# A change to a kernel

A Trainium2 kernel in raw Bass. Each change is traced through the code before it is run; then its result is given, and at the end why.

## The inputs

From the reference program:

~~~python
kernel_name = 'mk_vit_tower_postln_d2_tok_img768_r4_66b065'
~~~

The reference program's inputs, by name, type and shape:

~~~text
x: float32 [32, 3, 84, 84]
L0_tok_conv_w: float32 [192, 3, 16, 16]
L0_tok_conv_b: float32 [192]
L0_tok_pos_table: float32 [1024, 192]
L0_attn_Wq: float32 [192, 48]
L0_attn_Wkv: float32 [192, 384]
L0_attn_Wproj: float32 [192, 192]
L0_attn_bproj: float32 [192]
L0_ffn_Wg: float32 [192, 8]
L0_ffn_W1: float32 [8, 192, 768]
L0_ffn_b1: float32 [8, 768]
L0_ffn_W2: float32 [8, 768, 192]
L0_ffn_b2: float32 [8, 192]
L1_attn_Wq: float32 [192, 384]
L1_attn_Wk: float32 [192, 384]
L1_attn_Wv: float32 [192, 192]
L1_attn_lambda_p: float32 [12, 1, 1]
L1_attn_Wo: float32 [192, 192]
L1_attn_bo: float32 [192]
L1_ffn_Wg: float32 [8, 192]
L1_ffn_bg: float32 [8]
L1_ffn_Wqkv: float32 [576, 192]
L1_ffn_bqkv: float32 [576]
L1_ffn_Wproj: float32 [192, 192]
L1_ffn_bproj: float32 [192]
L1_ffn_A: float32 [8, 16, 192]
L1_ffn_ba: float32 [8, 16]
L1_ffn_Bm: float32 [8, 576, 16]
L1_ffn_bb: float32 [8, 576]
~~~

## The kernel

This version passes the check below. Parts that the changes do not touch are left out, as marked.

~~~python
from contextlib import ExitStack
import concourse.bass as bass
from concourse import mybir
F32 = mybir.dt.float32
F32R = mybir.dt.float32r
BF16 = mybir.dt.bfloat16
I32 = mybir.dt.int32
ALU = mybir.AluOpType
ACT = mybir.ActivationFunctionType
AX = mybir.AxisListType
B, CIN, IMG, PATCH = 32, 3, 84, 16
SIDE = 32
NB = IMG // PATCH
N = NB * NB
T = B * N
C = 192
CA, CB = 128, C - 128
# ... lines 18 to 22 left out
IG = 4
G = B // IG
GT = IG * N
HALF = T // 2
# ... lines 27 to 37 left out
H0, D0 = 8, 24
HG0 = H0 // 2
CH = HG0 * D0
KV = 2 * C
WC = 256
# ... lines 43 to 47 left out
MOEC = [("tri", 128), ("every", 128), ("iota128", 128), ("ids", 3 * PICKS), ("thr", THR), ("before", (E + 1) * E), ("over", E),
        ("iota_blk", NBLK), ("spare_row", NBLK)]
EXACT = 3 * 128 + 3 * PICKS
W0A = [("wkv0", KV), ("wq0", 128), ("wp0", 2 * C), ("wg0", E)]
W0B = [("wkv0", KV), ("wq0", 128), ("wg0", E), ("b2", C)]
# ... lines 53 to 57 left out
def view(ap, dims):
    return bass.AP(tensor=ap.tensor, offset=ap.offset, ap=[list(ap.ap[0])] + [list(d) for d in dims])
def build(nc, io):
    with ExitStack() as ctx:
        def sb(name, shape, dt=F32, scope=ctx):
            return scope.enter_context(nc.sbuf_tensor(name, shape, dt))
        def sem(name):
            return ctx.enter_context(nc.semaphore(name))
        ps = ctx.enter_context(nc.psum_tensor("ps", [128, 8, 512], F32))
# ... lines 67 to 69 left out
        def col(pack, cols, name, r0=0, r1=None):
            at = 0
            for n, width in cols:
                if n == name:
                    return pack[r0:r1 if r1 else pack.shape[0], at:at + width]
                at += width
# ... lines 76 to 82 left out
        thresholds, before, over_base = (col(moec, MOEC, n) for n in ("thr", "before", "over"))
# ... lines 84 to 101 left out
        x_tok = sb("x_tok", [128, TT, C])
        h_tok = sb("h_tok", [128, TT, C])
        stats = sb("stats", [128, TT, 6])
        mv = sb("mv", [128, TT, 2])
        veps = sb("veps", [128, TT])
        rstd = sb("rstd", [128, TT])
        xa = sb("xa", [CA, TP])
        xb = sb("xb", [CB + 1, TP])
        xpa = sb("xpa", [CA, 32 * B])
        xpb = sb("xpb", [104, 32 * B])
        gate_w = sb("gate_w", [128, 8, G, E])
# ... lines 113 to 126 stand in the diff
        early.close()
        late = ExitStack()
        v_bd = sb("v_bd", [128, B, 3, 64], scope=late)
        p1 = sb("p1", [128, 2, 3, HQ, 32], scope=late)
        ob = sb("ob", [CB + 1, T], scope=late)
        hwT = sb("hwT", [128, 32 * B], scope=late)
        with ExitStack() as moe:
            sb("below_wqk", [128, 2624], scope=moe)
            wqk_hi = sb("wqk_hi", [128, 4 * C], F32R, scope=moe)
            wqk_lo = sb("wqk_lo", [128, 4 * C], F32R, scope=moe)
# ... lines 137 to 147 left out
        with ExitStack() as first:
# ... lines 149 to 151 left out
            wkv_hi = sb("wkv_hi", [128, 2, KV], F32R, scope=first)
            wkv_lo = sb("wkv_lo", [128, 2, KV], F32R, scope=first)
# ... lines 154 to 191 left out
        v_f = sb("v_f", [128, G, C])
        hw_tok = sb("hw_tok", [128, G, 128])
# ... lines 194 to 206 left out
        pool_set = sem("pool_set")
        vbd_zero = sem("vbd_zero")
        warm_set, pos_in = sem("warm_set"), sem("pos_in")
        pos_ready = sem("pos_ready")
        pat_high, pat_low = sem("pat_high"), sem("pat_low")
        chunk_done, conv_done = sem("chunk_done"), sem("conv_done")
        tail_copied, tail_summed = sem("tail_copied"), sem("tail_summed")
        x0_done = sem("x0_done")
        x0_high, x0_low, x0_tails = sem("x0_high"), sem("x0_low"), sem("x0_tails")
        wkv_high, wkv_low = sem("wkv_high"), sem("wkv_low")
# ... lines 217 to 223 stand in the diff
        s0_shifted, s0_exp = sem("s0_shifted"), sem("s0_exp")
        inv_ready, a0_ready, a0_last = sem("inv_ready"), sem("a0_ready"), sem("a0_last")
        a0T_ready, a0T_done = sem("a0T_ready"), sem("a0T_done")
        o0_ready, o0_act, o0_dve = sem("o0_ready"), sem("o0_act"), sem("o0_dve")
        proj_ready = sem("proj_ready")
        summed = sem("summed")
        veps_ready, rstd_ready = sem("veps_ready"), sem("rstd_ready")
        x_ready = sem("x_ready")
        dve_chain = sem("dve_chain")
        x_cast, x_split, x_twice = sem("x_cast"), sem("x_split"), sem("x_twice")
# ... lines 234 to 262 left out
        def spread(dst, src, j):
            whole = 512 // N
            cut = 512 - whole * N
            if j == 0:
                return [(view(dst[:, 0:1], [[32, whole], [1, N]]), view(src[:, 0:1], [[N, whole], [1, N]])),
                        (dst[:, 32 * whole:32 * whole + cut], src[:, whole * N:512])]
            rest = N - cut
            return [(dst[:, 32 * whole + cut:32 * whole + N], src[:, 0:rest]),
                    (view(dst[:, 32 * (whole + 1):32 * (whole + 1) + 1], [[32, B - whole - 1], [1, N]]),
                     view(src[:, rest:rest + 1], [[N, B - whole - 1], [1, N]]))]
        def dense(x):
            return x.rearrange("p (b n) -> p b n", n=N)
        def unpadded(x):
            return view(x[:, 0:1], [[32, B], [1, N]])
# ... lines 277 to 283 left out
        def images(x, n):
            return view(x[:, 32 * HALF_IMG * n:32 * HALF_IMG * n + 1], [[32, HALF_IMG], [1, N]])
# ... lines 286 to 294 left out
            return j + sum(b < j for b in B2_AFTER)
        Y_ENDS = {y_uses(j): (ys_done, j + 1) for j in range(NBLK)} | {y_uses(j) + 1: (b2_done, p + 1) for j, p in B2_AFTER.items()}
        def queries_out(quad, n):
            par, a = quad // 2, quad % 2
            rr = slice(32 * quad, 32 * quad + 32)
            return (q0[rr, par, a, 8 * n:8 * n + 8, :],
                    view(ps[rr, 6 + n, N * par:N * par + 1], [[2 * N, 8], [1, N]]))
        def slotted(x, n):
            return view(x[:, 16 * B * n:16 * B * n + 1], [[32, B // 2], [1, N]])
# ... lines 304 to 310 stand in the diff
                n0 = (rr - 2 * h * N) % 4
                count = len(range(n0, 2 * N, 4))
                src = ps[32 * h:32 * h + D0, O0_BANK[half], n0:n0 + 1]
                at = 2 * HALF * half + (2 * h * N + n0) // 4
                dst = o0[32 * rr:32 * rr + D0, at:at + 1]
                pairs.append((view(dst, [[16 * N, 2], [2 * N, B // 4], [1, count]]),
                              view(src, [[512, 2], [2 * N, B // 4], [4, count]])))
# ... lines 318 to 325 stand in the diff
        def _(sp):
            def load(dst, src, s):
                sp.dma_start(dst, src).then_inc(s, 16)
                return 16
            for k in range(KCH):
                load(pat[:, k, :], io["pat"][128 * k:128 * k + 128, :], patch_in[k])
                if k == 1:
                    load(pos_t[:, :, :], io["pos_t"].rearrange("p (s n) -> p s n", s=2), pos_in)
            load(w0a[:, :], io["w0a"], w0_in)
# ... lines 335 to 347 left out
            for p in range(PAIRS):
# ... lines 349 to 351 left out
                load(io["x_rows"][128 * t0:128 * t0 + n * (t1 - t0), :].rearrange("(t p) c -> p t c", p=n), x_tok[0:n, t0:t1, :], rows_out)
# ... lines 353 to 360 left out
            for p in range(PAIRS):
                t0, t1 = 2 * p, min(2 * p + 2, TT)
                n = rows(t0)
                for k in range(TOPK):
                    r0 = T * k + 128 * t0
                    load(y2[0:n, t0:t1, k, :], io["y_rows"][r0:r0 + n * (t1 - t0), :].rearrange("(t p) c -> p t c", p=n), y2_in[p])
            for t in range(TT):
                sp.wait_ge(x_ready, 3 * TT + t + 1)
                load(io["out"][128 * t:128 * t + rows(t), :], x_tok[0:rows(t), t, :], out_sent)
            sp.wait_ge(out_sent, 16 * TT)
        @block.gpsimd
        def _(pool):
            count = {}
            def fill(ap, value, s):
                pool.memset(ap, value).then_inc(s, 1)
                count[s] = count.get(s, 0) + 1
                pool.wait_ge(s, count[s])
            fill(xpb[:, :], 0.0, pool_set)
            fill(xpb[CB:CB + 1, :], 1.0, pool_set)
# ... lines 380 to 386 stand in the diff
            fill(xa[:, T:TP], 0.0, pool_set)
            fill(xb[0:CB, T:TP], 0.0, pool_set)
            fill(mv[:, :, :], 1.0, pool_set)
            fill(neg_half[:, :], -0.5, pool_set)
            fill(xb[CB:CB + 1, :], 1.0, pool_set)
            pool.wait_ge(wkv_high, 3)
            pool.tensor_tensor(wkv_lo[:, 0, :], wkv0a, wkv_hi[:, 0, :].bitcast(F32), ALU.subtract).then_inc(wkv_low, 1)
            pool.wait_ge(wkv_low, 1)
            pool.tensor_tensor(wkv_lo[0:CB, 1, :], wkv0b, wkv_hi[0:CB, 1, :].bitcast(F32), ALU.subtract).then_inc(wkv_low, 1)
            pool.wait_ge(wkv_low, 2)
            pool.tensor_tensor(wkv_lo[CB:128, 1, :], wkv0b, wkv_hi[0:CB, 1, :].bitcast(F32), ALU.subtract).then_inc(wkv_low, 1)
            pool.wait_ge(wkv_low, 3)
            def low_first(n):
                pool.wait_ge(x0_done, 2 * n + 2)
                pool.wait_ge(x0_high, 2 * n + 2)
                pool.tensor_tensor(slotted(x0_tail[CB:128], n), dense_half(xpb[0:CB], n), slotted(x0_tail[0:CB], n).bitcast(F32), ALU.subtract).then_inc(x0_tails, 1)
# ... lines 403 to 405 left out
            for r in range(3):
                pool.wait_ge(inv_ready, r + 1)
                wait(pool, a0T_ready, r - 1)
                for gg in range(2):
                    out, part, inv = weighted0(r, gg)
                    ins = pool.tensor_tensor(out, part, inv, ALU.mult)
                ins.then_inc(a0_ready, 1)
                pool.wait_ge(a0_ready, r + 1)
            def rsqrt(layer):
                for pair in range(PAIRS):
                    ts = slice(2 * pair, min(2 * pair + 2, TT))
# ... lines 417 to 420 left out
            fill(xgb[CB:CB + 1, :, :], 1.0, vbd_zero)
            pool.wait_ge(proj_ready, TT)
            fill(v_bd[:, :, :, :], 0.0, vbd_zero)
            fill(p1[:, :, :, :, N:32], 0.0, vbd_zero)
            fill(ob[CB:CB + 1, :], 1.0, vbd_zero)
            fill(hwT[:, :], 0.0, vbd_zero)
            fill(lam[:, :, :, :], 1.0, vbd_zero)
            fill(xpa[:, :], 0.0, vbd_zero)
            fill(xpb[0:CB, :], 0.0, vbd_zero)
            def split_wqk():
                pool.wait_ge(wqk_cast, 2)
                pool.tensor_tensor(wqk_lo[:, :], wqk1a, wqk_hi[:, :].bitcast(F32), ALU.subtract).then_inc(wqk_split, 1)
                pool.wait_ge(wqk_split, 1)
                pool.tensor_tensor(wqk_tail[CB:128, :], wqk1b, wqk_tail[0:CB, :].bitcast(F32), ALU.subtract).then_inc(wqk_split, 1)
# ... lines 435 to 456 left out
            fill(qT[:, :, :, HALF:HALF + 8], 0.0, vbd_zero)
            fill(xt_lo[CB:128, :].bitcast(F32), 0.0, vbd_zero)
            rsqrt(1)
            def low_parts(n):
# ... lines 461 to 465 left out
                pool.tensor_tensor(tokens(x_lo, n), images(xpa, n), tokens(x_hi, n).bitcast(F32), ALU.subtract).then_inc(x_split, 1)
                pool.wait_ge(x_cast, 3 * n + 2)
                pool.tensor_tensor(tokens(xt_lo[0:CB], n), images(xpb[0:CB], n), tokens(xt_hi[0:CB], n).bitcast(F32), ALU.subtract).then_inc(x_split, 1)
            def place_values(call, n, first, last):
                pool.wait_ge(v_flat, 4 * call + 2 * n + 2)
                if call:
                    pool.wait_ge(o1_ready, G)
                pool.wait_ge(x_split, 2 * n + 2)
                for k in range(first, last):
                    i, h = k // HQ, k % HQ
                    src = view(v_f[32 * i:32 * i + 32, 4 * n, 16 * h:16 * h + 1], [[C, 4], [64, 3], [1, 16]])
                    dst = view(v_bd[32 * h:32 * h + 32, 4 * n * IG + i, 0, 16 * h:16 * h + 1], [[IG * C, 4], [64, 3], [1, 16]])
# ... lines 478 to 493 left out
            add_sets(2)
            pool.wait_ge(p1_ready, 3)
            place_values(0, 1, 4, 10)
            add_sets(3)
            pool.wait_ge(p1_ready, 4)
            place_values(0, 1, 10, 16)
            for g in range(4, G):
                add_sets(g)
            rsqrt(2)
# ... lines 503 to 509 stand in the diff
        @block.tensor
        def _(pe):
            def keep_busy(bank, n, width=128):
                for _ in range(n):
                    pe.matmul(ps[:, bank, 0:width], ident, w1a[:, 0:width] if width > 128 else ident, start=True, stop=True)
            def to_channels(layer, first, tiles):
                for t in tiles:
                    n = rows(t)
                    at = 128 * (t % 4)
# ... lines 519 to 527 left out
                    pe.transpose(ps[:, first + t // 4, at:at + n], x_tok[0:n, t, 0:CA], ident[0:n, 0:n])
                    pe.transpose(ps[0:CB, first + 2 + t // 4, at:at + n], x_tok[0:n, t, CA:C], ident[0:n, 0:n]).then_inc(xT_ready, 1)
# ... lines 530 to 534 left out
            for k in range(KCH):
                hi, lo = pat_hi[:, k % 2, :], pat_lo[:, k % 2, :]
                first, final = k == 0, k == KCH - 1
                for n in range(2):
                    tok = slice(WC + HALF * n, WC + HALF * n + HALF)
                    pe.wait_ge(pat_high, 3 * k + n + 2)
                    pe.matmul(ps[:, n, 0:HALF], hi[:, 0:CA], hi[:, tok], start=first, stop=False)
                pe.wait_ge(pat_low, 4 * k + 2)
                for n in range(2):
                    tok = slice(WC + HALF * n, WC + HALF * n + HALF)
                    pe.matmul(ps[:, n, 0:HALF], lo[:, 0:CA], hi[:, tok], start=False, stop=False)
                    pe.matmul(ps[:, 2 + n, 0:HALF], hi[:, CA:WC], hi[:, tok], start=first, stop=False)
                for n in range(2):
                    tok = slice(CA + HALF * n, CA + HALF * n + HALF)
                    pe.wait_ge(pat_low, 4 * k + n + 3)
                    pe.matmul(ps[:, n, 0:HALF], hi[:, 0:CA], lo[:, tok], start=False, stop=final)
                    mm = pe.matmul(ps[:, 2 + n, 0:HALF], hi[:, CA:WC], lo[:, tok], start=False, stop=final)
# ... lines 552 to 555 left out
            def queries(n):
                tok = slice(HALF * n, HALF * n + HALF)
                pe.wait_ge(x0_done, 2 * n + 2)
                pe.matmul(ps[:, 6 + n, 0:HALF], wq0a, xpa[:, tok], start=True, stop=False)
                pe.matmul(ps[:, 6 + n, 0:HALF], wq0b, xpb[0:CB + 1, tok], start=False, stop=True).then_inc(q0_ready, 1)
            def keys_values(g):
                out = ps[:, 4 + g % 2, 0:KV]
                if g == 0:
                    pe.wait_ge(wkv_low, 3)
                if g % 4 == 0:
# ... lines 566 to 571 stand in the diff
                    pe.wait_ge(x0_low, g // 4 + 1)
                pe.matmul(out, padded(x0_lo, g), wkv_hi[:, 0, :], start=False, stop=False)
                if g % 4 == 0:
                    pe.wait_ge(x0_tails, g // 4 + 1)
                pe.matmul(out, padded(x0_tail, g), wkv_hi[:, 1, :], start=False, stop=False)
# ... lines 577 to 590 stand in the diff
                    pe.wait_ge(a0_ready, r + 1)
# ... lines 592 to 597 stand in the diff
                                      a0[:, r % 2, j // 2, 2 * (j % 2):2 * (j % 2) + 2, :, :], ident)
                mm.then_inc(a0T_ready, 1)
            def by_queries(r):
                pe.wait_ge(a0T_done, r + 1)
                if r == 0:
                    pe.wait_ge(q0_act, 2)
                    pe.wait_ge(q0_dve, 2)
                if r == 2:
                    pe.wait_ge(s0_shifted, 4)
                for j in range(4):
# ... lines 608 to 611 left out
            def residual(t):
                n, cols = rows(t), slice(128 * t, 128 * t + rows(t))
                out = tok_bank(2, t)
                pe.matmul(out[:, 0:CA], xpa[:, cols], ident, start=(t % 2 == 0), stop=False, skip_group_check=True)
                pe.matmul(out[:, CA:C], xpb[0:CB + 1, cols], ident[0:CB + 1, 0:CB], start=False, stop=False, skip_group_check=True)
            def project0(t):
                n = rows(t)
                for s in range(2):
                    mm = pe.matmul(tok_bank(2, t), view(o0[:, 256 * t + s:256 * t + s + 1], [[2, n]]), wp0[:, s, :],
                                   start=False, stop=(s == 1), skip_group_check=True)
                mm.then_inc(proj_ready, 1)
            pe.wait_ge(w0_in, 32)
            pe.wait_ge(pool_set, PREP)
# ... lines 625 to 647 stand in the diff
            pe.wait_ge(s0_shifted, 4)
            for t in range(4):
                residual(t)
            turn_a0(2)
            by_queries(2)
            turn_a0(3)
            by_queries(3)
            pe.wait_ge(a0T_done, 4)
            for t in range(4, TT):
                residual(t)
# ... lines 658 to 662 left out
            def turn_pair(p):
                if p == 0:
                    keep_busy(1, 2)
                for t in range(2 * p, min(2 * p + 2, TT)):
                    n, at = rows(t), 128 * (t % 2)
                    pe.wait_ge(x_ready, t + 1)
                    pe.transpose(ps[:, X_BANK[p], at:at + n], x_tok[0:n, t, 0:CA], ident[0:n, 0:n])
                    mm = pe.transpose(ps[:, X_BANK[p], 256 + at:256 + at + n], x_tok[0:n, t, CB:C], ident[0:n, 0:n])
# ... lines 671 to 673 left out
            def logits(p):
                pe.wait_ge(xab_done, p + 1)
                for t in range(2 * p, min(2 * p + 2, TT)):
                    cols = slice(128 * t, 128 * t + 128)
# ... lines 678 to 689 left out
            for t in range(TT - 1):
                pe.matmul(ps[:, 5, E * (t + 1):E * (TT + 1)].rearrange("p (t e) -> p t e", e=E), every, view(pick_mask[:, t, :], [[0, TT - t], [1, E]]),
# ... lines 692 to 762 left out
            def scores(call, g, slots):
                if g >= 2:
                    pe.wait_ge(s1_shifted, G * call + g - 1)
                for bank, slot, row, stack in slots:
                    for i in range(IG):
                        tok = GT * g + N * i
                        keys = k_bd[row:row + 64, stack, :, tok:tok + N]
                        at = tok - HALF * (g // 4)
                        mm = pe.matmul(ps[32 * i:32 * i + 32, 2 * (g % 2) + bank, 4 * N * slot:4 * N * slot + 4 * N],
                                       qT[row:row + 64, stack, g // 4, at:at + 32], keys, start=True, stop=True)
                mm.then_inc(s1_ready, 1)
            def turn(call, g):
                n = G * call + g
# ... lines 776 to 781 left out
            def times_v(call, g):
                n = G * call + g
# ... lines 784 to 788 left out
                for b in range(3):
                    for i in range(IG):
                        rr = 64 * (b % 2)
                        at = (128 if b == 2 else 0) + N * i
                        mm = pe.matmul(ps[rr:rr + 64, 5, at:at + N], v_bd[:, IG * g + i, b, :],
                                       p1T[:, g % 2, b, 32 * i:32 * i + N], start=True, stop=True)
                mm.then_inc(o1_ready, 1)
            def project(call, t, wa, wb):
                pe.wait_ge(o1_done, G * call + last_group(t) + 1)
                if t >= 4 and t % 2 == 0:
                    pe.wait_ge(summed, PAIRS * (1 + call) + t // 2 - 1)
                cols = slice(128 * t, 128 * t + rows(t))
# ... lines 801 to 803 left out
            def late_steps(call, slots, wa, wb):
                for step in range(4, G + 3):
                    if step < G + 2:
                        keep_busy(2 * (step % 2), 1, 384)
                    if step < G:
# ... lines 809 to 811 left out
                    if step <= G + 1:
# ... lines 813 to 817 left out
                for t in range(TT):
                    if last_group(t) + 4 > G + 2:
# ... lines 820 to 828 left out
            def split_job(n, job):
                kind, stack = QK_ORDER[job]
                at = (2 * C if kind == "k" else 0) + 128 * stack
                cols, tok = slice(at, at + 128), slice(n * HALF, n * HALF + HALF)
# ... lines 833 to 835 left out
                pe.matmul(out, wqk_hi[:, cols], x_hi[:, tok], start=True, stop=False)
                pe.matmul(out, wqk_lo[:, cols], x_hi[:, tok], start=False, stop=False)
                pe.matmul(out, wqk_tail[:, cols], xt_hi[:, tok], start=False, stop=False)
                if job == 0:
                    pe.wait_ge(x_split, 2 * n + 2)
                pe.matmul(out, wqk_hi[:, cols], x_lo[:, tok], start=False, stop=False)
                pe.matmul(out, wqk_tail[:, cols], xt_lo[:, tok], start=False, stop=True).then_inc(qk_ready, 1)
# ... lines 843 to 886 left out
            adapters(range(4, G)).then_inc(logits_ready, 1)
# ... lines 888 to 946 left out
        def _(act):
            def copy(out, in_):
                return act.activation(out, in_, ACT.Copy)
            def channels_out(layer, first):
                for j in range(2):
                    act.wait_ge(xT_ready, TURN[layer] * TT + (4 if j == 0 else TT))
                    outs = spread(xpa, ps[:, first + j, :], j)
                    for out, in_ in outs:
                        ins = copy(out, in_)
                    ins.then_inc(xa_done, 1)
            for k in range(KCH):
# ... lines 958 to 961 left out
                copy(hi[:, 0:C], pat[:, k, 0:C]).then_inc(pat_high, 1)
                for n in range(2):
                    copy(hi[:, WC + HALF * n:WC + HALF * n + HALF], pat[:, k, C + HALF * n:C + HALF * n + HALF]).then_inc(pat_high, 1)
            act.wait_ge(w0_in, 32)
            copy(wkv_hi[:, 0, :], wkv0a).then_inc(wkv_high, 1)
            copy(wkv_hi[0:CB, 1, :], wkv0b).then_inc(wkv_high, 1)
            copy(wkv_hi[CB:128, 1, :], wkv0b).then_inc(wkv_high, 1)
            def tail_out(n):
                act.wait_ge(conv_done, n + 1)
                copy(xpb[0:CB, HALF * n:HALF * n + HALF], ps[CB:128, 2 + n, 0:HALF]).then_inc(tail_copied, 1)
            def x0_heads(n):
                act.wait_ge(x0_done, 2 * n + 1)
                copy(slotted(x0_hi, n), dense_half(xpa, n)).then_inc(x0_high, 1)
            def x0_ends(n):
                act.wait_ge(x0_done, 2 * n + 2)
# ... lines 977 to 983 stand in the diff
                    ins = copy(*queries_out(quad, n))
                ins.then_inc(q0_act, 1)
            def exp0(r):
                act.wait_ge(s0_shifted, r + 1)
                act.activation(e0[:, r % 2], s0[:, r % 2], ACT.Exp, scale=D0 ** -0.5).then_inc(s0_exp, 1)
            def a0T_out(r):
                act.wait_ge(a0T_ready, r + 1)
                copy(a0T[:, 4 * r:4 * r + 4, :], ps[:, 4 + r % 2, :]).then_inc(a0T_done, 1)
            def o0_out(half):
                act.wait_ge(o0_ready, half + 1)
                for h in (2, 3):
                    for out, in_ in reorder(h, half):
                        ins = copy(out, in_)
                ins.then_inc(o0_act, 1)
            act.wait_ge(pool_set, PREP)
            tail_out(0)
            x0_heads(0)
            tail_out(1)
            x0_ends(0)
            x0_heads(1)
            x0_ends(1)
            q0_out(0)
# ... lines 1006 to 1014 stand in the diff
            a0T_out(1)
            exp0(3)
            a0T_out(2)
            o0_out(0)
            a0T_out(3)
            o0_out(1)
            act.wait_ge(moec_in, 16)
            copy(moec_h[:, :], moec[:, 0:EXACT]).then_inc(moec_cast, 1)
            for p in range(PAIRS):
                c0, n = 256 * p, min(256, T - 256 * p)
                act.wait_ge(x_turned, p + 1)
                copy(xa[:, c0:c0 + n], ps[:, X_BANK[p], 0:n])
                copy(xb[0:CB, c0:c0 + n], ps[CB:128, X_BANK[p], 256:256 + n]).then_inc(xab_done, 1)
# ... lines 1028 to 1032 left out
            copy(wqk_hi[:, :], wqk1a).then_inc(wqk_cast, 1)
            copy(wqk_tail[0:CB, :], wqk1b).then_inc(wqk_cast, 1)
            act.wait_ge(gT_ready, 1)
            copy(gatesT[:, 0:512], ps[0:E, 0, 0:512])
            copy(gatesT[:, 512:T], ps[0:E, 1, 0:T - 512]).then_inc(gT_done, 1)
            for j in range(NBLK):
# ... lines 1039 to 1041 left out
                z = view(ps[:, z_bank(j), 0:1], [[1, HID]])
# ... lines 1043 to 1045 left out
            def channels_out_half(first, last):
# ... lines 1047 to 1050 left out
                for out, in_ in spread(xpa, ps[:, first, :], 0):
                    ins = copy(out, in_)
                ins.then_inc(ch_act, 1)
                for out, in_ in spread(xpb[0:CB], ps[0:CB, first + 2, :], 0):
                    ins = copy(out, in_)
                ins.then_inc(ch_act, 1)
            def high_parts(n):
                if n == 0:
                    act.wait_ge(ch_act, 2)
                copy(tokens(x_hi, n), images(xpa, n)).then_inc(x_cast, 1)
                copy(tokens(xt_hi[0:CB], n), images(xpb[0:CB], n)).then_inc(x_cast, 1)
                copy(tokens(xt_hi[CB:128], n), images(xpb[0:CB], n)).then_inc(x_cast, 1)
            def values_out(call, n):
# ... lines 1064 to 1066 left out
                for k in range(2):
                    g = 4 * n + 2 * k
                    copy(v_f[:, g:g + 2, :], ps[:, V_BANKS[call][n][k], :].rearrange("p (g c) -> p g c", g=2)[:, :, 0:C]).then_inc(v_flat, 1)
            def queries_done(stack, n, src):
                copy(qT[:, stack, n, 0:HALF], src).then_inc(qk_act, 1)
# ... lines 1072 to 1075 left out
            def exp_out(call, g):
                act.wait_ge(s1_shifted, G * call + g + 1)
# ... lines 1078 to 1081 left out
            def p1T_out(call, g):
                act.wait_ge(p1T_ready, G * call + g + 1)
                if g >= 2 or call:
                    act.wait_ge(o1_ready, G * call + g - 1)
                copy(p1T[:, g % 2, :, :], ps[:, 4, 0:384]).then_inc(p1T_done, 1)
            def o_out(call, g):
                act.wait_ge(o1_ready, G * call + g + 1)
                copy(oa[:, GT * g:GT * g + GT], ps[:, 5, 0:GT])
                copy(ob[0:CB, GT * g:GT * g + GT], ps[0:CB, 5, 128:128 + GT]).then_inc(o1_done, 1)
            def late_steps(call):
                for step in range(4, G + 3):
                    if step < G:
                        exp_out(call, step)
                    if step <= G + 1:
# ... lines 1096 to 1129 left out
            for out, in_ in spread(xpa, ps[:, 1, :], 1):
                ins = copy(out, in_)
            ins.then_inc(ch_act, 1)
            gate_exp(1, G)
            def adapted_out(n):
                act.wait_ge(hwT_ready, n + 1)
                copy(hwT[:, 512 * n:512 * n + 512], ps[:, 7, :]).then_inc(hw_done, 1)
            adapted_out(0)
            adapted_out(1)
            def product_out(n, job):
# ... lines 1140 to 1146 left out
                else:
                    copy(qT[0:64, stack, n, 0:HALF], ps[64:128, FF_BANKS[n][job], 0:HALF])
# ... lines 1149 to 1165 left out
        def _(dve):
            links = [0]
            def link(ins):
                links[0] += 1
                ins.then_inc(dve_chain, 1)
                dve.wait_ge(dve_chain, links[0])
            def over(ap, n):
                return bass.AP(tensor=ap.tensor, offset=ap.offset, ap=[list(d) for d in ap.ap] + [[0, n]])
            dve.memset(warm[:, :], 0.0).then_inc(warm_set, 1)
            for k in range(KCH):
# ... lines 1176 to 1179 left out
                dve.tensor_tensor(lo[:, 0:CA], pat[:, k, 0:CA], hi[:, 0:CA].bitcast(F32), ALU.subtract).then_inc(pat_low, 1)
                dve.tensor_tensor(hi[:, C:WC], pat[:, k, CA:C], hi[:, CA:C].bitcast(F32), ALU.subtract).then_inc(pat_low, 1)
                for n in range(2):
                    dve.wait_ge(pat_high, 3 * k + n + 2)
                    dve.tensor_tensor(lo[:, CA + HALF * n:CA + HALF * n + HALF], pat[:, k, C + HALF * n:C + HALF * n + HALF],
                                      hi[:, WC + HALF * n:WC + HALF * n + HALF].bitcast(F32), ALU.subtract).then_inc(pat_low, 1)
# ... lines 1186 to 1189 left out
            def low0(n):
                dve.wait_ge(x0_done, 2 * n + 1)
                dve.wait_ge(x0_high, 2 * n + 1)
                dve.tensor_tensor(slotted(x0_lo, n), dense_half(xpa, n), slotted(x0_hi, n).bitcast(F32), ALU.subtract).then_inc(x0_low, 1)
            def x0_out(n):
                tok = slice(HALF * n, HALF * n + HALF)
                dense0 = lambda x: x.rearrange("p (b t) -> p b t", t=N)
                again = lambda m, s: view(pos[0:m, s, 0:1], [[0, B // 2], [1, N]])
                dve.wait_ge(conv_done, n + 1)
                dve.tensor_tensor(dense0(xpa[:, tok]), dense0(ps[:, n, 0:HALF]), again(CA, 0), ALU.add).then_inc(x0_done, 1)
# ... lines 1200 to 1202 left out
                dve.tensor_tensor(dense0(xpb[0:CB, tok]), dense0(xpb[0:CB, tok]), again(CB, 1), ALU.add).then_inc(tail_summed, 1)
                dve.wait_ge(tail_summed, n + 1)
                dve.tensor_tensor(xpb[0:CB, tok], xpb[0:CB, tok], ps[0:CB, 2 + n, 0:HALF], ALU.add).then_inc(x0_done, 1)
                if n:
                    low0(1)
            dve.wait_ge(pos_ready, 2)
            dve.wait_ge(pool_set, PREP)
            x0_out(0)
            x0_out(1)
            def q0_out(n):
                dve.wait_ge(q0_ready, n + 1)
                for quad in (1, 3):
                    ins = dve.tensor_copy(*queries_out(quad, n))
# ... lines 1216 to 1226 stand in the diff
                ins = dve.reciprocal(st0[:, 2 + r % 2, :], st0[:, 1, :])
                if r < 3:
                    ins.then_inc(inv_ready, 1)
                    return
                link(ins)
                dve.wait_ge(a0T_ready, r - 1)
                for gg in range(2):
# ... lines 1234 to 1247 stand in the diff
                for j in range(2):
                    dve.wait_ge(xT_ready, TURN[layer] * TT + (4 if j == 0 else TT))
                    n = 512 if j == 0 else T - 512
                    outs = spread(xpb[0:CB], ps[0:CB, first + 2 + j, :], j)
                    for out, in_ in outs:
                        ins = dve.tensor_copy(out, in_)
                    ins.then_inc(xb_done, 1)
            for half in range(2):
                dve.wait_ge(o0_ready, half + 1)
                for h in (0, 1):
# ... lines 1258 to 1260 left out
            def stats_of(layer, pair, first, res):
                t0, t1 = 2 * pair, min(2 * pair + 2, TT)
                n = rows(t0)
                if layer == 1:
                    dve.wait_ge(y2_in[pair], 16 * TOPK)
                    for t in range(t0, t1):
                        ins = dve.scalar_tensor_tensor(h_tok[0:n, t, :], y2[0:n, t, 0, :], pick_at[0:n, 1, t:t + 1], res[0:n, t, :], ALU.mult, ALU.add)
                    ins.then_inc(y2_half, 1)
                    dve.wait_ge(y2_half, pair + 1)
                    for t in range(t0, t1):
                        ins = dve.scalar_tensor_tensor(h_tok[0:n, t, :], y2[0:n, t, 1, :], pick_at[0:n, 1, TT + t:TT + t + 1], h_tok[0:n, t, :], ALU.mult, ALU.add)
# ... lines 1272 to 1274 left out
                else:
                    dve.wait_ge(proj_ready, (layer - (layer > 1)) * TT + t1)
                    dve.tensor_tensor(h_tok[0:n, t0:t1, :], ps[0:n, first, 0:(t1 - t0) * C].rearrange("p (t c) -> p t c", c=C),
# ... lines 1278 to 1280 left out
                for t in range(t0, t1):
                    ins = dve.bn_stats(stats[0:n, t, :], tok_bank(2, t) if layer == 0 else h_tok[0:n, t, :])
# ... lines 1283 to 1287 left out
            def normalized(layer, pair):
                dve.wait_ge(rstd_ready, PAIRS * layer + pair + 1)
                for t in range(2 * pair, min(2 * pair + 2, TT)):
                    n = rows(t)
                    h = tok_bank(2, t) if layer == 0 else h_tok[0:n, t, :]
                    dve.tensor_scalar(x_tok[0:n, t, :], h, mv[0:n, t, 0:1], rstd[0:n, t:t + 1],
                                      ALU.subtract, ALU.mult).then_inc(x_ready, 1)
# ... lines 1295 to 1300 left out
            layernorm(0, [2, 3, 4, 5], x_tok)
            def gating(n, factor, src):
                tiles = TT if n == 0 else G
                W = lambda k: gate_w[:, k, 0:tiles, :]
                S = lambda k: gate_s[:, k, 0:tiles]
                grid = view(iota8[:, 0:1], [[0, tiles], [1, E]])
# ... lines 1307 to 1309 left out
                else:
                    for g0, k in ((0, 3), (3, 3), (6, 2)):
                        ins = dve.tensor_copy(gate_w[:, 0, g0:g0 + k, :], view(adapter_out(g0)[:, 128:129], [[128 + E, k], [1, E]]))
                    ins.then_inc(logits_read, 1)
                dve.wait_ge(logits_read, n + 1)
                link(dve.tensor_reduce(S(0), W(0), AX.X, ALU.max))
                dve.tensor_tensor(W(1), W(0), over(S(0), E), ALU.subtract).then_inc(shift_ready, 1)
                for pick in range(2):
                    src, top, hot = W(0) if pick == 0 else W(5), S(pick), W(3 + pick)
                    if pick:
                        link(dve.scalar_tensor_tensor(W(5), W(3), -3.0e38, W(0), ALU.mult, ALU.add))
                        link(dve.tensor_reduce(S(1), W(5), AX.X, ALU.max))
                    link(dve.tensor_tensor(W(6), src, over(top, E), ALU.is_equal))
                    link(dve.tensor_tensor(W(7), W(6), grid, ALU.mult))
                    link(dve.tensor_reduce(S(2 + pick), W(7), AX.X, ALU.min))
                    link(dve.tensor_tensor(hot, grid, over(S(2 + pick), E), ALU.is_equal))
# ... lines 1326 to 1329 left out
                link(dve.tensor_reduce(S(4), W(2), AX.X, ALU.add))
                link(dve.reciprocal(S(5), S(4)))
                link(dve.tensor_tensor(W(7), W(2), over(S(5), E), ALU.mult))
# ... lines 1333 to 1338 left out
            link(dve.tensor_tensor(over_cmp[:, :].rearrange("p (e m) -> p e m", m=THR), over(totals, THR), view(thresholds, [[0, E], [1, THR]]), ALU.is_gt))
            link(dve.tensor_reduce(over_count[:, :], over_cmp[:, :].rearrange("p (e m) -> p e m", m=THR), AX.X, ALU.add))
            link(dve.tensor_tensor(over_part[:, :, :], view(over_count[:, :], [[0, E + 1], [1, E]]), before.rearrange("p (i n) -> p i n", i=E + 1), ALU.mult))
            link(dve.tensor_reduce(over_at[:, :], over_part[:, :, :], AX.X, ALU.add))
            link(dve.scalar_tensor_tensor(over_to[:, :], over_at[:, 0:E], 128.0, over_base, ALU.mult, ALU.add))
            link(dve.scalar_tensor_tensor(places[:, 0], rank, 128.0, view(over_to[:, :], [[0, TT], [1, E]]), ALU.is_ge, ALU.mult))
            link(dve.tensor_tensor(places[:, 1], rank, places[:, 0], ALU.add))
            link(dve.tensor_tensor(picked[:, :, :, :], hot, view(places[:, 1, 0, 0:1], [[0, TOPK], [1, TT * E]]).rearrange("p k (t e) -> p k t e", e=E), ALU.mult))
            link(dve.tensor_reduce(pick_at[:, 0, :].rearrange("p (k t) -> p k t", k=TOPK), picked[:, :, :, :], AX.X, ALU.add))
# ... lines 1348 to 1352 left out
            link(dve.tensor_tensor(in_blk[:, :, :], over(slots[:, 1, :], NBLK), view(iota_blk, [[0, PICKS], [1, NBLK]]), ALU.is_equal))
            dve.tensor_tensor(blk_ids[:, :, :, :], over(in_blk[:, :, :], 3), view(ids, [[3, PICKS], [0, NBLK], [1, 3]]), ALU.mult)
            for k in range(TOPK):
                part = slice(TT * k, TT * k + TT)
                dve.tensor_tensor(in_row[:, part, :], over(slot_row[:, part], 128), view(iota128, [[0, TT], [1, 128]]), ALU.is_equal).then_inc(onehot_ready, 1)
            link(dve.tensor_tensor(picked[:, :, :, :], hot, view(gates[:, 0, 0:1], [[0, TOPK], [1, TT * E]]).rearrange("p k (t e) -> p k t e", e=E), ALU.mult))
            dve.tensor_reduce(pick_at[:, 1, :].rearrange("p (k t) -> p k t", k=TOPK), picked[:, :, :, :], AX.X, ALU.add)
# ... lines 1360 to 1366 left out
            link(dve.tensor_tensor(blk_cmp[:, :, :], view(over_at[:, 1:E + 1], [[0, NDYN], [1, E]]), over(iota_blk[:, E:NBLK], E), ALU.is_le))
            link(dve.tensor_reduce(blk_sum[:, :], blk_cmp[:, :, :], AX.X, ALU.add))
# ... lines 1369 to 1378 left out
            for j in range(NBLK):
# ... lines 1380 to 1386 left out
                if j in B2_AFTER:
# ... lines 1388 to 1391 left out
                    dve.tensor_tensor(x_tok[0:n, t0:t1, :], ps[0:n, Y_BANK[(use + 1) % 2], 0:(t1 - t0) * C].rearrange("p (t c) -> p t c", c=C),
                                      x_tok[0:n, t0:t1, :], ALU.add).then_inc(b2_done, 1)
            layernorm(1, [0, 1, 2, 3], x_tok)
            def keys_out(bank, stack, n):
                src = ps[:, bank, 0:HALF]
                dve.tensor_tensor(k_bd[:, stack, :, n * HALF:n * HALF + HALF], view(src, [[0, HQ], [1, HALF]]),
                                  over(head_mask1[:, :], HALF), ALU.mult).then_inc(qk_dve, 1)
# ... lines 1399 to 1413 left out
            def attention(call, two_sets):
                def shift(g):
                    n = G * call + g
                    dve.wait_ge(s1_ready, n + 1)
                    first = 2 * (g % 2)
                    if two_sets:
                        parts = [(0, 24, view(ps[:, first, 0:1], [[512, 2], [N, 12], [1, N]]))]
                    else:
                        parts = [(0, 8, view(ps[:, first, 0:1], [[N, 8], [1, N]])), (8, 12, view(ps[:, first + 1, 0:1], [[N, 4], [1, N]]))]
                    for a, b, src in parts:
# ... lines 1424 to 1430 left out
                        link(dve.tensor_reduce(top2, src, AX.X, ALU.max))
                        ins = dve.tensor_tensor(s, src, over(top2, N), ALU.subtract)
                    ins.then_inc(s1_shifted, 1)
                def norm(g):
                    n = G * call + g
# ... lines 1436 to 1438 left out
                    total, inv, coef = (st1[:, g % 2, j, 0:k] for j in (1, 2, 3))
                    link(dve.tensor_reduce(total, e, AX.X, ALU.add))
                    link(dve.reciprocal(inv, total))
                    p = p1[:, g % 2]
                    if two_sets:
                        link(dve.tensor_tensor(coef, inv, lam[:, :, :, :].rearrange("p a b c -> p (a b c)"), ALU.mult))
                        dve.tensor_tensor(e, e, over(coef, N), ALU.mult).then_inc(e_scaled, 1)
                    else:
                        dve.wait_ge(p1T_ready, n - 1)
                        dve.tensor_tensor(view(p[:, 0, 0, 0:1], [[256, 2], [32, HQ], [1, N]]),
                                          e[:, 0:8].rearrange("p (a b) m -> p a b m", a=2),
                                          over(inv[:, 0:8].rearrange("p (a b) -> p a b", a=2), N), ALU.mult)
                        dve.tensor_tensor(p[:, 1, :, 0:N], e[:, 8:12], over(inv[:, 8:12], N), ALU.mult).then_inc(p1_ready, 1)
                for step in range(G + 1):
                    if step < G:
# ... lines 1454 to 1457 left out
            layernorm(2, PROJ_BANKS, x_tok)
# ... lines 1459 to 1463 left out
            def adapt(n):
                dve.wait_ge(gates_ready, 2)
                for g0, k in [(0, 3), (3, 1)] if n == 0 else [(4, 2), (6, 2)]:
                    src = view(adapter_out(g0)[:, 0:1], [[128 + E, k], [R, E], [1, R]])
                    ins = dve.tensor_tensor(hw_tok[:, g0:g0 + k, :].rearrange("p g (e r) -> p g e r", r=R), src, over(gates[:, g0:g0 + k, :], R), ALU.mult)
# ... lines 1469 to 1479 left out
            layernorm(3, PROJ_BANKS, x_tok)
def kernel(**inputs):
# ... lines 1482 to 1487 left out
    tok = np.arange(T)
    row = np.arange(128)
    at = np.arange(NB) * SIDE // NB
    pos = a["L0_tok_pos_table"].reshape(SIDE, SIDE, C)[at][:, at].reshape(N, C)
# ... lines 1492 to 1505 left out
    wq0[:, :, :, :D0] = a["L0_attn_Wq"].reshape(C, 1, 2, D0)
    wp0 = np.zeros((4, 32, 2, C), np.float32)
    wp0[:, :D0] = a["L0_attn_Wproj"].reshape(2, 4, D0, C).transpose(1, 2, 0, 3)
    wp0[0, D0, 0] = a["L0_attn_bproj"]
# ... lines 1510 to 1532 left out
    moec = {
# ... lines 1534 to 1536 left out
        "over": everywhere(128 * (E - 1 - e_of)), "iota_blk": everywhere(blk - E),
# ... lines 1538 to 1545 left out
    for s, part in ((0, slice(0, CA)), (1, slice(CA, C))):
# ... lines 1547 to 1567 left out
~~~

## The check

Each version is built for the chip and then run in the instruction-level simulator with its race detector on. The run must end, and the outputs must be finite and agree with the reference within bounds. A version can fail by a data race, a semaphore race, a deadlock, NaN or inf, wrong values, a read of memory that it has not written, or a refusal by the build. The simulator fills memory that was never written with NaN and refuses most reads of bytes that still belong to an earlier tile.

## Change 1, to the kernel above

~~~diff
--- before.py
+++ after.py
@@ -113,14 +113,15 @@
         gate_s = sb("gate_s", [128, 6, G])
         gates = sb("gates", [128, G, E])
         gatesT = sb("gatesT", [E, T])
+        s0 = view(h_tok[:, 0, 0:1], [[16 * D0, 2], [D0, 16], [1, D0]])
+        e0 = view(x_tok[:, 0, 0:1], [[16 * D0, 2], [D0, 16], [1, D0]])
         early = ExitStack()
-        kv0 = sb("kv0", [128, G, 2 * H0, 32], scope=early)
+        k0 = sb("k0", [128, G, H0, 32], scope=early)
+        v0 = sb("v0", [128, 4, H0, IG, D0], scope=early)
         q0 = sb("q0", [128, 2, 2, B // 2, N], scope=early)
         st0 = sb("st0", [128, 4, 16], scope=early)
         a0 = sb("a0", [128, 2, 2, IG, 2, 32], scope=early)
         o0 = sb("o0", [128, 2 * T], scope=early)
-        s0 = sb("s0", [128, 2, 16, D0], scope=early)
-        e0 = sb("e0", [128, 2, 16, D0], scope=early)
         a0T = sb("a0T", [128, 16, 128], scope=early)
         pat_hi = sb("pat_hi", [128, 2, WC + T], F32R, scope=early)
         pat_lo = sb("pat_lo", [128, 2, CA + T], F32R, scope=early)
@@ -217,7 +218,7 @@
         xT_ready = sem("xT_ready")
         xa_done, xb_done = sem("xa_done"), sem("xb_done")
         kv_ready = sem("kv_ready")
-        kv_act = sem("kv_act")
+        kv_act, kv_dve = sem("kv_act"), sem("kv_dve")
         q0_ready = sem("q0_ready")
         q0_act, q0_dve = sem("q0_act"), sem("q0_dve")
         s0_ready, s0_act, s0_dve = sem("s0_ready"), sem("s0_act"), sem("s0_dve")
@@ -304,7 +305,12 @@
         def dense_half(x, n):
             return view(x[:, HALF * n:HALF * n + 1], [[N, B // 2], [1, N]])
         def round_of(r):
-            return view(ps[:, 0, 96 * r:96 * r + 1], [[512, IG], [D0, 4], [1, D0]])
+            return ps[:, r, 0:16 * D0].rearrange("p (k e) -> p k e", e=D0)
+        def keys0(g, r0, r1):
+            return k0[r0:r1, g, :, 0:D0], ps[r0:r1, 4 + g % 2, 0:C].rearrange("p (h e) -> p h e", e=D0)
+        def values0(g, i):
+            return (v0[32 * i:32 * i + 32, g % 4, :, i, :],
+                    ps[32 * i:32 * i + 32, 4 + g % 2, C:KV].rearrange("p (h e) -> p h e", e=D0))
         def reorder(h, half):
             pairs = []
             for rr in range(4):
@@ -318,8 +324,8 @@
             return pairs
         O0_BANK = [6, 0]
         def weighted0(r, gg):
-            inv = st0[:, 2 + r % 2, :].rearrange("p (i g a) -> p g i a", i=IG, g=2)[:, gg]
-            return (a0[:, r % 2, gg, :, :, 0:D0], e0[:, r % 2].rearrange("p (i g a) e -> p g i a e", i=IG, g=2)[:, gg],
+            inv = st0[:, 2 + r % 2, :].rearrange("p (g a i) -> p g i a", i=IG, g=2)[:, gg]
+            return (a0[:, r % 2, gg, :, :, 0:D0], e0[:, r % 2].rearrange("p (g a i) e -> p g i a e", i=IG, g=2)[:, gg],
                     bass.AP(tensor=inv.tensor, offset=inv.offset, ap=[list(d) for d in inv.ap] + [[0, D0]]))
         block = ctx.enter_context(nc.Block())
         @block.sync
@@ -380,7 +386,8 @@
             fill(x0_hi[:, :].bitcast(F32), 0.0, pool_set)
             fill(x0_lo[:, :].bitcast(F32), 0.0, pool_set)
             fill(x0_tail[:, :].bitcast(F32), 0.0, pool_set)
-            fill(kv0[:, :, 0:H0, D0:32], 0.0, pool_set)
+            fill(k0[:, :, :, D0:32], 0.0, pool_set)
+            fill(v0[:, :, :, :, :], 0.0, pool_set)
             fill(q0[:, :, :, :, :], 0.0, pool_set)
             fill(a0[:, :, :, :, :, D0:32], 0.0, pool_set)
             fill(o0[:, :], 1.0, pool_set)
@@ -503,7 +510,7 @@
             place_values(1, 0, 0, 16)
             place_values(1, 1, 0, 16)
             rsqrt(3)
-        PREP = 14
+        PREP = 15
         PROJ_BANKS = [6, 7, 6, 7]
         def last_group(t):
             return (128 * t + rows(t) - 1) // GT
@@ -566,6 +573,7 @@
                     pe.wait_ge(x0_high, g // 2 + 2)
                 if g >= 2:
                     pe.wait_ge(kv_act, g - 1)
+                    pe.wait_ge(kv_dve, g - 1)
                 pe.matmul(out, padded(x0_hi, g), wkv_hi[:, 0, :], start=True, stop=False)
                 pe.matmul(out, padded(x0_hi, g), wkv_lo[:, 0, :], start=False, stop=False)
                 if g % 4 == 0:
@@ -577,14 +585,12 @@
                 pe.matmul(out, padded(x0_tail, g), wkv_lo[:, 1, :], start=False, stop=True).then_inc(kv_ready, 1)
             def keys_by_values(g):
                 pe.wait_ge(kv_act, g + 1)
-                if g and g % 2 == 0:
-                    pe.wait_ge(s0_shifted, g // 2)
+                pe.wait_ge(kv_dve, g + 1)
                 for a in range(2):
+                    at = IG * D0 * (2 * (g % 2) + a)
                     for h in range(HG0):
-                        for i in range(IG):
-                            tok = slice(32 * i, 32 * i + N)
-                            mm = pe.matmul(ps[32 * h:32 * h + 32, i, 48 * g + D0 * a:48 * g + D0 * a + D0],
-                                           kv0[tok, g, HG0 * a + h, :], kv0[tok, g, H0 + HG0 * a + h, 0:D0], start=True, stop=True)
+                        mm = pe.matmul(ps[32 * h:32 * h + 32, g // 2, at:at + IG * D0], k0[:, g, HG0 * a + h, :],
+                                       v0[:, g % 4, HG0 * a + h, :, :], start=True, stop=True)
                 mm.then_inc(s0_ready, 1)
             def turn_a0(r):
                 if r < 3:
@@ -592,6 +598,7 @@
                 else:
                     pe.wait_ge(a0_last, 1)
                 pe.wait_ge(kv_act, G)
+                pe.wait_ge(kv_dve, G)
                 wait(pe, a0T_done, r - 1)
                 for j in range(4):
                     mm = pe.transpose(ps[:, 4 + r % 2, 128 * j:128 * j + 128],
@@ -625,23 +632,14 @@
             queries(0)
             keys_values(0)
             keys_values(1)
-            keys_by_values(0)
-            keys_values(2)
-            keys_by_values(1)
-            keys_values(3)
-            keys_values(4)
-            keys_by_values(2)
-            keys_values(5)
-            keys_by_values(3)
-            keys_values(6)
-            keys_values(7)
-            keys_by_values(4)
-            keys_by_values(5)
+            for g in range(G - 2):
+                keys_by_values(g)
+                keys_values(g + 2)
+            keys_by_values(G - 2)
             queries(1)
+            keys_by_values(G - 1)
             pe.wait_ge(const_in, 16)
             turn_a0(0)
-            keys_by_values(6)
-            keys_by_values(7)
             by_queries(0)
             turn_a0(1)
             by_queries(1)
@@ -977,7 +975,11 @@
                 copy(slotted(x0_tail[0:CB], n), dense_half(xpb[0:CB], n)).then_inc(x0_high, 1)
             def kv_out(g):
                 act.wait_ge(kv_ready, g + 1)
-                copy(kv0[:, g, :, 0:D0], ps[:, 4 + g % 2, 0:KV].rearrange("p (h e) -> p h e", e=D0)).then_inc(kv_act, 1)
+                if g >= 4:
+                    act.wait_ge(s0_ready, g - 3)
+                for i in range(3):
+                    copy(*values0(g, i))
+                copy(*keys0(g, 0, 96)).then_inc(kv_act, 1)
             def q0_out(n):
                 act.wait_ge(q0_ready, n + 1)
                 for quad in (0, 2):
@@ -1006,9 +1008,11 @@
             for g in range(4):
                 kv_out(g)
             exp0(0)
-            for g in range(4, G):
-                kv_out(g)
+            kv_out(4)
+            kv_out(5)
             exp0(1)
+            kv_out(6)
+            kv_out(7)
             q0_out(1)
             a0T_out(0)
             exp0(2)
@@ -1216,11 +1220,10 @@
                 ins.then_inc(q0_dve, 1)
             def shift0(r):
                 dve.wait_ge(s0_ready, 2 * r + 2)
-                link(dve.tensor_reduce(st0[:, 0, :].rearrange("p (i k) -> p i k", i=IG), round_of(r), AX.X, ALU.max))
+                link(dve.tensor_reduce(st0[:, 0, :], round_of(r), AX.X, ALU.max))
                 if r >= 2:
                     dve.wait_ge(s0_exp, r - 1)
-                dve.tensor_tensor(s0[:, r % 2].rearrange("p (i k) e -> p i k e", i=IG), round_of(r),
-                                  over(st0[:, 0, :].rearrange("p (i k) -> p i k", i=IG), D0), ALU.subtract).then_inc(s0_shifted, 1)
+                dve.tensor_tensor(s0[:, r % 2], round_of(r), over(st0[:, 0, :], D0), ALU.subtract).then_inc(s0_shifted, 1)
             def norm0(r):
                 dve.wait_ge(s0_exp, r + 1)
                 link(dve.tensor_reduce(st0[:, 1, :], e0[:, r % 2], AX.X, ALU.add))
@@ -1234,14 +1237,27 @@
                     out, part, inv = weighted0(r, gg)
                     ins = dve.tensor_tensor(out, part, inv, ALU.mult)
                 ins.then_inc(a0_last, 1)
+            def kv_out(g):
+                dve.wait_ge(kv_ready, g + 1)
+                if g >= 4:
+                    dve.wait_ge(s0_ready, g - 3)
+                dve.tensor_copy(*values0(g, 3))
+                dve.tensor_copy(*keys0(g, 96, 128)).then_inc(kv_dve, 1)
             q0_out(0)
+            for g in range(3):
+                kv_out(g)
             shift0(0)
+            kv_out(3)
+            kv_out(4)
             norm0(0)
             shift0(1)
+            kv_out(5)
+            kv_out(6)
             norm0(1)
+            shift0(2)
+            kv_out(7)
+            norm0(2)
             q0_out(1)
-            shift0(2)
-            norm0(2)
             shift0(3)
             norm0(3)
             def channels_out(layer, first):
~~~

### Trace

1. The hunks in order.
 - Allocation: `kv0` becomes `k0` [128,8,8,32] and `v0` [128,4,8,4,24]. `s0` and `e0` become views of `h_tok` and `x_tok`.
 - Semaphores: `kv_dve` is new.
 - Helpers: `round_of(r)` reads bank r, columns 0:384. `keys0`, `values0` are new.
 - `weighted0`: order changes from (i g a) to (g a i).
 - Pool: two fills replace one; `PREP` is 15.
 - PE: `keys_values`, `keys_by_values`, `turn_a0` wait on `kv_dve`. One 128-row matmul replaces four per head. The `s0_shifted` wait goes, and the sequence is reordered.
 - ACT: `kv_out` does quadrants 0 to 2 and its order with `exp0` changes.
 - DVE: `kv_out` for quadrant 3, with a new order.

2. Constants: N = 25, T = 800, HALF = 400, G = 8, GT = 100, TT = 7, KV = 384.

3. Does the block form give the same product? `values0(g, i)` writes rows 32i..32i+31 only in block i of `v0[:, g % 4]`; other blocks hold the fill's zeros, and the blocks sit at the same place on every reuse. The matmul over 128 rows gives, in column 24i+e, the sum over image i's rows only. Rows 25..31 of an image now take part. They come from `x0_hi`, `x0_lo` and `x0_tail`, which are filled with 0 and written only at 25 of each 32 slots by `slotted`. No bias matmul is printed, so the extra rows are zero.

4. Are all read bytes written? `k0[..., D0:32]` is filled; `k0[..., 0:D0]` gets rows 0..95 from ACT and 96..127 from DVE. `v0` is filled whole. Fills: xpb twice, x0 three, k0, v0, q0, a0, o0 make 10, then xa, xb, mv, neg_half, the xb row: 15 = `PREP`. ACT and DVE both wait on it before `kv_out`.

5. Layout: `at = 96 * (2 * (g % 2) + a)`, so index k = at/24 + i = 8(g%2) + 4a + i, which is (g a i). `weighted0` yields [i, a, e] with strides 24, 96, 1, against `a0[..., gg, :, :, 0:D0]` of shape [4, 2, 24]. For g = 7, a = 1: columns 288..383 of bank 3, inside `0:384`.

6. Slot reuse of `v0`: g = 4 writes slot 0 after `s0_ready >= 1`, which is `keys_by_values(0)` complete; g = 7 needs 4. Both engines have the wait. The Trainium skill's TensorE page says matmuls complete in program order, so the increment on the last one covers all of them.

7. Do ACT and DVE collide in bank 4 + g%2? ACT reads partitions 0..95, DVE 96..127. The PSUM page of the Trainium skill says different quadrants of one bank may be accessed at once. PE rewrites that bank for g only after `kv_act` and `kv_dve` reach g-1. `turn_a0(0)` writes bank 4 after both reach 8.

8. The removed `s0_shifted` wait: before, all rounds shared banks 0..3. Now round r has bank r alone, and DVE reads it after `s0_ready >= 2r+2`, when both its g are done. PE then writes bank r+1. The next writes to banks 0..3 are `by_queries(2)` and `by_queries(3)`, after `s0_shifted >= 4`, and `residual`, after the same wait. The first writes meet conv results in these banks: `kv_dve >= 1` follows DVE's `x0_out(1)` and `kv_act >= 1` follows `tail_out(1)`, in FIFO order. Closed.

9. Deadlock walk.
 - PE kv0, kv1; ACT and DVE take 0, 1; kbv0, kv2, kbv1 give `s0_ready` 2; kv3; kbv2 needs `kv_dve` 3, which DVE reaches before `shift0(0)`.
 - `shift0(0)` has its 2; DVE takes 3. kv4 needs 3, kbv3 needs 4. DVE takes 4; `norm0(0)` needs `exp0(0)`, placed after ACT's 3 and needing `s0_shifted` 1. Good.
 - `shift0(1)` needs `s0_ready` 4, met after kbv3. DVE takes 5, 6; kv6 needs 5, kbv5 and kv7 need 6. `norm0(1)` needs `exp0(1)`, after ACT's 5.
 - `shift0(2)` needs 6, from kbv5. DVE takes 7 with `kv_ready` 8. kbv6, `queries(1)`, kbv7 and `turn_a0(0)` run with both counts at 8.
 - `norm0(2)` needs `exp0(2)`, behind `q0_out(1)` and `a0T_out(0)`; those need `queries(1)` and `turn_a0(0)`, both issued before `by_queries(0)`.
 - DVE `q0_out(1)` then lifts `q0_dve` to 2, so `by_queries(0)` goes. `shift0(3)` has `s0_ready` 8; `norm0(3)` wants `a0T_ready` 2, from `turn_a0(1)`. No cycle.

10. Do `exp0(2)` and `norm0(2)` overwrite data Pool still reads? `exp0(2)` follows `a0T_out(0)`, hence `a0_ready` 1, hence Pool's use of `e0` slot 0 and `st0` slot 2. `exp0(3)` follows `a0T_out(1)` likewise. `shift0(2)` waits `s0_exp` 1 and `shift0(3)` 2.

11. Aliases: 768 elements fit in the 1344 of `h_tok` and `x_tok`. `x_tok` is first written by `normalized(0)`, after `proj_ready`, which follows every `a0_ready` and `a0_last`; layer 0 takes h from PSUM. `h_tok` is first written in layer 1. Closed on the printed lines.

12. Space: the early set changes from 15936 to 15424 elements, 2 KiB less. The addresses of `o0` and `a0T` move: `o0` ends at 9408 (was 8384), `a0T` spans 9408..11456 (was 9920..11968), `pat_hi` starts at 11456. `late` is filled after `proj_ready` reaches TT, and `wqk_hi` is cast later still. The start of the `first` scope is in lines left out. An offset beyond the old `s0` and `e0` is likely; its exact value cannot be tested.

13. Operands: start partitions are 0, 32, 64, 96; DVE and ACT write SBUF; matmul output is 32 x 96 fp32 in one bank.

14. Weighing: no printed line shows a fault. The riskiest new access is the `v0` slot overwrite from two engines, closed by `act.wait_ge(s0_ready, g - 3)` and its DVE twin. The residual risk is the shifted overlay of step 12. The forecast is a pass.

Verdict before the run: it passes the check (chance of passing: 84 in 100).

### Result

The version passed the check. It also gave the right result on a Trainium2 chip.

## Why change 1 passed

A near version failed with a data race:

~~~text
PsumBankConflict: PSUM bank conflict (core 0): Activation READ(ps) and the earlier DVE READ(ps) both use PSUM bank 4, partitions 64-95, and nothing orders them: the earlier instruction is DVE instruction #38 and engine Activation is only synchronized with DVE instructions through #34.
Prior Instruction I-3255 : DVE TensorCopy wait:S[kv_ready]>=1 out=[dt.float32@v0_set+196656:[[3072, 32], [96, 8], [1, 24]]] in=[dt.float32@ps_set+264384:[[4096, 32], [1, 192]]] 
Current Instruction I-2801 : ACT Activation out=[dt.float32@k0_set:[[2048, 128], [32, 8], [1, 24]]] in=[dt.float32@ps_set+2048:[[4096, 128], [1, 192]], 0, 1, 0] func=ActivationFunctionType.Copy  update:S[kv_act]++1
~~~

From that version to this one:

~~~diff
--- before.py
+++ after.py
@@ -307,4 +307,6 @@
         def round_of(r):
             return ps[:, r, 0:16 * D0].rearrange("p (k e) -> p k e", e=D0)
+        def keys0(g, r0, r1):
+            return k0[r0:r1, g, :, 0:D0], ps[r0:r1, 4 + g % 2, 0:C].rearrange("p (h e) -> p h e", e=D0)
         def values0(g, i):
             return (v0[32 * i:32 * i + 32, g % 4, :, i, :],
@@ -976,7 +978,7 @@
                 if g >= 4:
                     act.wait_ge(s0_ready, g - 3)
-                copy(*values0(g, 0))
-                copy(*values0(g, 1))
-                copy(k0[:, g, :, 0:D0], ps[:, 4 + g % 2, 0:C].rearrange("p (h e) -> p h e", e=D0)).then_inc(kv_act, 1)
+                for i in range(3):
+                    copy(*values0(g, i))
+                copy(*keys0(g, 0, 96)).then_inc(kv_act, 1)
             def q0_out(n):
                 act.wait_ge(q0_ready, n + 1)
@@ -1240,6 +1242,6 @@
                 if g >= 4:
                     dve.wait_ge(s0_ready, g - 3)
-                dve.tensor_copy(*values0(g, 2))
-                dve.tensor_copy(*values0(g, 3)).then_inc(kv_dve, 1)
+                dve.tensor_copy(*values0(g, 3))
+                dve.tensor_copy(*keys0(g, 96, 128)).then_inc(kv_dve, 1)
             q0_out(0)
             for g in range(3):
~~~

The easiest place to break is bank `4 + g % 2`, which ACT and DVE now drain together. For a group both wait on `kv_ready` and, from g = 4, on `s0_ready`, never on each other, so nothing orders one against the other. What keeps this right is the split by quadrant: ACT does `values0(g, i)` for i = 0, 1, 2 and `copy(*keys0(g, 0, 96))`, partitions 0 to 95. DVE does `values0(g, 3)` and `keys0(g, 96, 128)`, partitions 96 to 127.

The near version shows what this prevents. Its DVE copied `values0(g, 2)`: the input offset 264384 is 64 × 4096 + 4 × 512 + 192, so partitions 64 to 95 of bank 4, columns from 192. Its ACT key copy read all 128 partitions of bank 4. The columns differ (keys 0 to 191, values 192 to 383), but the message reports a conflict in that bank and quadrant even for two reads. The PSUM page of the Trainium skill gives the same rule, bank and 32-partition quadrant, reads included.

Across groups, `pe.wait_ge(kv_act, g - 1)` and `pe.wait_ge(kv_dve, g - 1)` hold PE off a bank until both readers have finished. Each increment sits on the last copy of its in-order engine. Block sums stay exact because `fill(v0[:, :, :, :, :], 0.0, pool_set)` zeroes the off-blocks, and each image writes only its own block.

The trace in hindsight. Step 7 decided it: it separated ACT and DVE by quadrant and closed PE's rewrite with the two waits. Steps 3, 6, 8 and 9 closed the block product, `v0` reuse, the dropped `s0_shifted` wait and the cross-engine cycle. Recounted: 15 fills, 15936 and 15424 elements, and the `at` offsets.

Step 11's claim that `h_tok` is first written in layer 1 rests partly on left-out lines around the `else` branch of `stats_of`. Step 12's offset of the `first` scope was an inference. The passing check leaves no fault from either in the simulator, and the chip run, reported separately, also gave the right result. Step 14 ranked `v0` slot reuse as riskiest; the shared PSUM bank was the place the near version broke.

To carry over. When a PSUM evacuation is split between ACT and DVE with no semaphore between them, list for every copy the bank and the 32-partition quadrants it reads. Disjoint columns do not separate them, and reads against reads count.
